# A change to a kernel

A Trainium2 kernel in raw Bass. Each change is traced through the code before it is run; then its result is given, and at the end why.

## The inputs

From the reference program:

~~~python
kernel_name = 'mk_xattn_ffn_d1_seqx_r8_1e18ba'
~~~

The reference program's inputs, by name, type and shape:

~~~text
x: float32 [4, 512, 128]
ctx_768: float32 [4, 77, 96]
L0_xattn_Wq: float32 [128, 128]
L0_xattn_bq: float32 [128]
L0_xattn_Wkv: float32 [256, 96]
L0_xattn_bkv: float32 [256]
L0_xattn_Wo: float32 [128, 128]
L0_xattn_bo: float32 [128]
L0_ffn_gate_w: float32 [8, 128]
L0_ffn_wg: float32 [8, 512, 128]
L0_ffn_wu: float32 [8, 512, 128]
L0_ffn_wd: float32 [8, 128, 512]
~~~

## The kernel

This version passes the check below. Parts that the changes do not touch are left out, as marked.

~~~python
from contextlib import ExitStack
import concourse.bass as bass
from concourse import mybir
ALU = mybir.AluOpType
ACT = mybir.ActivationFunctionType
F32 = mybir.dt.float32
F32R = mybir.dt.float32r
BF16 = mybir.dt.bfloat16
U32 = mybir.dt.uint32
X = mybir.AxisListType.X
P = 128
B, L, D = 4, 512, 128
LT = L // P
NT = B * LT
M, C = 77, 96
H, DH = 16, 8
G = 4
QD = H // G
E, I, TOPK = 8, 512, 2
IC = I // P
EPS = 1e-5
SCALE = float(DH) ** -0.5
ROW_HI, ROW_LO, ROW_KLO, ROW_MAX = 0, 8, 16, 24
SPAN = B * L + P
TILES = B * L * TOPK // P + E - 1
DUMMY = TILES - B * L * TOPK // P
ROWW = D + 2
RET = B * L * TOPK
LAST = TILES - 1
STAGED = 5
WARM = 24
def xattn_moe(nc, x, ctxT, wq, bq, wk, wv, wo, bo, gateT, wgu, wd, low, out):
    xg = nc.dram_tensor("xg", (E * SPAN + DUMMY * P, ROWW), F32, kind="Internal").ap()
    yr = nc.dram_tensor("yr", (RET + P, D), F32, kind="Internal").ap()
    with ExitStack() as ctx:
        def sb(name, shape, dt=F32):
            return ctx.enter_context(nc.sbuf_tensor(name, shape, dt))
        def sem(name):
            return ctx.enter_context(nc.semaphore(name))
# ... lines 40 to 48 left out
        wgu_s = sb("wgu_s", [D, STAGED, 2 * I])
        split = sb("split", [P, E, 2, 2 * I], F32R)
        whi, wlo = split[:, :, 0], split[:, :, 1]
        split_words = split[:].rearrange("p e n w -> p (e n w)")
        KS, KS_AT = QD * B * G * M, E * 2 * 2 * I - QD * B * G * M
        wd_s = sb("wd_s", [P, E, IC * D])
        ident = sb("ident", [P, P])
        before = sb("before", [P, P], BF16)
        ones = sb("ones", [P, P], BF16)
        negpow = sb("negpow", [P, LT])
# ... lines 59 to 63 left out
        mv1 = sb("mv1", [P, B, LT, 2])
        ve1 = sb("ve1", [P, B, LT])
# ... lines 66 to 69 left out
        Q_AT = 4
        qs = [split[:, Q_AT].rearrange("p n (i l) -> p (n i) l", l=L), sb("qs_odd", [P, QD, L], F32R)]
        kr = split_words[:, 0:QD * B * M].rearrange("p (n m) -> p n m", n=QD)
        ks = split_words[:, KS_AT:KS_AT + KS].rearrange("p (i b g m) -> p i b g m", i=QD, b=B, g=G)
        vp = sb("vp", [M, B, 2, 2, G, 32])
        nmx = sb("nmx", [P, 2, LT, G, QD])
        nmp = sb("nmp", [P, 2, LT, 2, G * QD], F32R)
        nmT = sb("nmT", [2 * H, 2, L], F32R)
        ER = 4
# ... lines 79 to 84 left out
        stat2 = sb("stat2", [P, LT, 6])
        mv2 = sb("mv2", [P, LT, 2])
        ve2 = sb("ve2", [P, LT])
        rstd2 = sb("rstd2", [P, LT])
        xs = sb("xs", [P, NT, TOPK, ROWW])
# ... lines 90 to 130 left out
        work = [ctx.enter_context(nc.psum_tensor(f"work{n}", [P, 512], F32)) for n in range(3)]
        opv = ctx.enter_context(nc.psum_tensor("opv", [P, 512], F32))
        st = ctx.enter_context(nc.psum_tensor("st", [P, G, 512], F32))
        hT_bank = [opv, work[2]]
        s_x = [sem(f"s_xin{b}") for b in range(B)]
        s_wk = sem("s_wk"); s_wq = sem("s_wq"); s_wvo = sem("s_wvo"); s_wgu = [sem(f"s_wgu{e}") for e in range(E)]; s_wd = sem("s_wd")
        s_id = sem("s_id"); s_cst = sem("s_cst"); s_pool = sem("s_pool")
        s_dve = sem("s_dve")
        s_stat1 = sem("s_stat1"); s_rstd1 = sem("s_rstd1"); s_xn = sem("s_xn"); s_xb = sem("s_xb")
        s_kps = sem("s_kps"); s_kr = sem("s_kr"); s_ksr = sem("s_ksr"); s_kz = sem("s_kz")
        s_ks = sem("s_ks"); s_ks2 = sem("s_ks2")
        s_vps = sem("s_vps"); s_vp = sem("s_vp")
        s_xT = sem("s_xT"); s_xnT = sem("s_xnT")
        s_q = sem("s_q"); s_qt = sem("s_qt"); s_qs = sem("s_qs")
        s_l = sem("s_l"); s_mx = sem("s_mx"); s_nt = sem("s_nt"); s_nmp = sem("s_nmp"); s_nm = sem("s_nm")
        s_nmd = [sem(f"s_nmd{n}") for n in range(2)]
        s_s = sem("s_s"); s_e = sem("s_e"); s_pv = sem("s_pv"); s_osb = sem("s_osb")
        s_ot = sem("s_ot"); s_an = sem("s_an"); s_at = sem("s_at"); s_anT = sem("s_anT")
        s_wo = sem("s_wo"); s_x2 = sem("s_x2"); s_stat2 = sem("s_stat2"); s_rstd2 = sem("s_rstd2")
        s_xs = sem("s_xs"); s_xs1 = sem("s_xs1"); s_x2t = sem("s_x2t"); s_x2T = sem("s_x2T")
        s_g = sem("s_g"); s_lg = sem("s_lg"); s_gap = sem("s_gap"); s_gexp = sem("s_gexp"); s_prob = sem("s_prob")
# ... lines 152 to 154 left out
        s_ld = [sem(f"s_ld{n}") for n in range(2)]
        s_meta = sem("s_meta")
        s_t = sem("s_t"); s_eT = sem("s_eT"); s_elo = sem("s_elo"); s_whi = sem("s_whi"); s_wlo = sem("s_wlo"); s_wlo2 = sem("s_wlo2"); s_gate = sem("s_gate"); s_up = sem("s_up")
        s_silu = sem("s_silu"); s_hid = sem("s_hid"); s_h = sem("s_h"); s_hT = sem("s_hT")
        s_d = sem("s_d"); s_y = sem("s_y")
        s_ret = [sem(f"s_ret{n}") for n in range(2)]
        s_yb = [sem(f"s_yb{n}") for n in range(B)]
        s_fin = sem("s_fin")
        PAIRS, EARLY = H // 2, 3
        split_at = dict(zip((3, 6, 7, 9, B * PAIRS - 6), range(Q_AT + 1)))
        ON_POOL = Q_AT
        def to_scores(b):
            return ([("X", b)] + [("Q", b, i) for i in range(QD)] +
                    [("R", b, lt, i) for lt in range(LT) for i in range(QD)] + [("T", b)])
        def from_values(b):
            return [[("O", b, 0)], [("O", b, 1)], [("A", b)], [("W", b)], [], [("Y", b)], [("G", b)], [("K", b)]]
        steps = [("M", 0), ("KP", 0), ("N", 0), ("KP", 1), ("KB", 0), ("KP", 2), ("KB", 1), ("KP", 3), ("KB", 2)]
        first = to_scores(0)
        steps += first[:2] + [("KB", 3)] + first[2:9] + [("M", 1)] + first[9:13] + [("N", 1)] + first[13:] + [("VP", 0)]
        queue = []
        for n in range(B * PAIRS + 1):
            b, j = divmod(n, PAIRS)
            if n < B * PAIRS:
                steps.append(("S", b, j))
            if n == 0 or (n + EARLY) % PAIRS == 0:
                nxt = (n + EARLY) // PAIRS + 1
                if nxt < B:
                    queue += to_scores(nxt)
            steps += queue[:3]
            queue = queue[3:]
            if n:
                steps.append(("V", (n - 1) // PAIRS, (n - 1) % PAIRS))
            if n in (1, 4):
                steps.append(("M", 2 + n // 4))
            if n in (2, 5):
                steps.append(("N", 2 + n // 4))
            if n in split_at:
                steps.append(("E", split_at[n]))
            if b and n < B * PAIRS:
                steps += from_values(b - 1)[j]
        steps += sum(from_values(B - 1), [])
        steps += [("E", e) for e in range(Q_AT + 1, E)]
        reader = {"X": (s_xnT, lambda b: b + 1), "Q": (s_qt, lambda b, i: QD * b + i + 1),
                  "R": (s_mx, lambda b, lt, i: NT * b + QD * lt + i + 1), "T": (s_nm, lambda b: b + 1),
                  "O": (s_an, lambda b, h: 2 * b + h + 1), "A": (s_anT, lambda b: b + 1),
                  "W": (s_x2, lambda b: b + 1), "Y": (s_x2T, lambda b: b + 1),
                  "G": (s_lg, lambda b: b + 1), "K": (s_pos, lambda b: b + 1)}
        uses = [s for s in steps if s[0] in reader]
        turn = {s: n for n, s in enumerate(uses)}
        def claim(eng, s):
            n = turn[s]
            if n >= 3:
                who, value = reader[uses[n - 3][0]]
                eng.wait_ge(who, value(*uses[n - 3][1:]))
            return work[n % 3]
        FIRST, STOP, UNROLL = 6, LAST, 4
        assert (STOP - FIRST) % UNROLL == 0 and UNROLL % 2 == 0
        def pipeline(eng, step):
            for t in range(-1, FIRST):
                step(t, t)
            with eng.Fori(0, (STOP - FIRST) // UNROLL) as i:
                for c in range(UNROLL):
                    step(UNROLL * i + FIRST + c, FIRST + c)
            for t in range(STOP, LAST + 3):
                step(t, t)
        def at_least(eng, s, value):
            if not isinstance(value, int) or value > 0:
                eng.wait_ge(s, value)
        block = ctx.enter_context(nc.Block())
        @block.sync
        def _(sp):
            def load_x(b):
                sp.dma_start(xb[:, b], x[b].rearrange("(t p) d -> p t d", p=P)).then_inc(s_x[b], 16)
            load_x(0)
            for dst, src in ((ctxT_s, ctxT), (wk_s, wk), (low_rows, low)):
                sp.dma_start(dst[:], src).then_inc(s_wk, 16)
            for dst, src in ((wq_s, wq), (bq_s, bq)):
                sp.dma_start(dst[:], src).then_inc(s_wq, 16)
            for b in range(1, B):
                load_x(b)
            for dst, src in ((wv_s, wv), (wo_s, wo), (bo_s, bo), (gateT_s, gateT)):
                sp.dma_start(dst[:], src).then_inc(s_wvo, 16)
            def load_wgu(e):
                sp.dma_start(wgu_s[:, e % STAGED, :], wgu[e]).then_inc(s_wgu[e], 16)
            for e in range(STAGED):
                load_wgu(e)
            for e in range(E):
                sp.dma_start(wd_s[:, e, :], wd[e]).then_inc(s_wd, 16)
            sp.wait_ge(s_pad, 1)
            sp.dma_start(xg[E * SPAN:E * SPAN + P * DUMMY, :].rearrange("(n p) w -> p n w", p=P),
                         padrow[:, None, :].to_broadcast([P, DUMMY, ROWW])).then_inc(s_padw, 16)
            for b in range(B):
                sp.wait_ge(s_nm, b + 1)
                for n in range(2):
                    sp.dma_start(qs[b % 2][ROW_MAX + n:P:32, :, :].bitcast(F32),
                                 nmT[H * n:H * n + H, b % 2, :].bitcast(F32)).then_inc(s_nmd[b % 2], 16)
                if b == 1:
                    for e in range(STAGED, E):
                        sp.wait_ge(s_wlo, e - STAGED + 1)
                        load_wgu(e)
            sp.wait_ge(s_tab, 1)
            for e in range(0, E, 2):
                at = sp.value_load(pad_at[0:1, e:e + 1], min_val=e * SPAN, max_val=e * SPAN + B * L)
                sp.dma_start(xg[bass.ds(at, P), :], padrow[:]).then_inc(s_padw, 16)
            sp.wait_ge(s_padw, 16 * (E + 1))
            sp.wait_ge(s_disp, 16 * NT * TOPK)
            blocks = xg.rearrange("(n p) w -> n p w", p=P)
            def load(t, c):
                blk = sp.value_load(tile_block[0:1, bass.ds(t, 1)], min_val=0, max_val=E * SPAN // P + DUMMY - 1)
                at_least(sp, s_t, t - 1)
                at_least(sp, s_meta, t - 1)
                sp.dma_start(xt[:, c % 2, :],
                             blocks[bass.ds(blk, 1)].rearrange("a p w -> (a p) w")).then_inc(s_ld[c % 2], 16)
            load(0, 0)
            load(1, 1)
            with sp.Fori(1, (TILES - 1) // 2) as i:
                for c in range(2):
                    load(2 * i + c, 2 + c)
            load(LAST, LAST)
            for n in range(2):
                sp.wait_ge(s_ret[n], 16 * ((TILES + 1 - n) // 2))
            for b in range(B):
                sp.dma_start(yb[:, LT * b:LT * b + LT].rearrange("p t k d -> p t (k d)"),
                             yr[TOPK * L * b:TOPK * L * (b + 1), :].rearrange("(t p k) d -> p t (k d)", p=P, k=TOPK)).then_inc(s_yb[b], 16)
            for b in range(B):
                sp.wait_ge(s_fin, 2 * b + 2)
                sp.dma_start(out[b].rearrange("(t p) d -> p t d", p=P), x2[:, b]).then_inc(s_out, 16)
            sp.wait_ge(s_out, 16 * B)
        @block.gpsimd
        def _(pool):
            pool.memset(ident[:], 0.0).then_inc(s_pool, 1)
            pool.memset(before[:], 1.0).then_inc(s_pool, 1)
            pool.wait_ge(s_pool, 1)
            pool.affine_select(out=ident[:], in_=ident[:], compare_op=ALU.not_equal, fill=1.0, base=0,
                               pattern=[[-1, P]], channel_multiplier=1).then_inc(s_id, 1)
            pool.memset(negpow[:], -0.5).then_inc(s_pool, 1)
            pool.memset(vp[:], 0.0).then_inc(s_pool, 1)
            done = 4
            def rstd_1(b):
                nonlocal done
                pool.wait_ge(s_stat1, b + 1)
                pool.tensor_scalar(ve1[:, b], mv1[:, b, :, 1], EPS, None, ALU.add).then_inc(s_pool, 1)
                done += 1
                pool.wait_ge(s_pool, done)
                pool.tensor_tensor(rstd1[:, b], ve1[:, b], negpow[:], ALU.pow).then_inc(s_rstd1, 1)
            rstd_1(0)
            for j in range(2):
                pool.memset(vp[:, :, :, j, :, 16 * j + DH:16 * j + DH + 1], 1.0).then_inc(s_cst, 1)
            pool.affine_select(out=before[:], in_=before[:], compare_op=ALU.is_gt, fill=0.0, base=0,
                               pattern=[[1, P]], channel_multiplier=-1).then_inc(s_cst, 1)
            pool.memset(ones[:], 1.0).then_inc(s_cst, 1)
            pool.iota(lane[:], [[1, E]], base=0, channel_multiplier=0,
                      allow_small_or_imprecise_dtypes=True).then_inc(s_cst, 1)
            pool.iota(head[:], [[SPAN, E]], base=0, channel_multiplier=0,
                      allow_small_or_imprecise_dtypes=True).then_inc(s_cst, 1)
            pool.iota(ret_row[:], [[TOPK * P, NT], [1, TOPK]], base=0, channel_multiplier=TOPK,
                      allow_small_or_imprecise_dtypes=True).then_inc(s_cst, 1)
            rstd_1(1)
            pool.memset(padrow[:], 0.0).then_inc(s_pool, 1)
            done += 1
            pool.wait_ge(s_pool, done)
            pool.iota(padrow[:, D + 1:D + 2], [[0, 1]], base=RET, channel_multiplier=1,
                      allow_small_or_imprecise_dtypes=True).then_inc(s_pad, 1)
# ... lines 318 to 320 left out
                      allow_small_or_imprecise_dtypes=True).then_inc(s_cst, 1)
            pool.iota(tile_no[:], [[1, TILES]], base=0, channel_multiplier=0,
                      allow_small_or_imprecise_dtypes=True).then_inc(s_cst, 1)
            pool.memset(one8[:], 1.0).then_inc(s_cst, 1)
            pool.wait_ge(s_wvo, 16 * 4)
            for b in range(B):
                if b >= 2:
                    rstd_1(b)
                pool.wait_ge(s_xn, b + 1)
                pool.tensor_tensor(xb[:, b], xb[:, b], bo_s[:, None, :].to_broadcast([P, LT, D]), ALU.add).then_inc(s_xb, 1)
                for e in ((), (), (0,), range(1, ON_POOL))[b]:
                    pool.wait_ge(s_whi, e + 1)
                    pool.tensor_tensor(wlo[:, e], wgu_s[:, e], whi[:, e].bitcast(F32), ALU.subtract).then_inc(s_wlo, 1)
            for b in range(B):
                pool.wait_ge(s_stat2, b + 1)
                pool.tensor_scalar(ve2[:], mv2[:, :, 1], EPS, None, ALU.add).then_inc(s_pool, 1)
                done += 1
                pool.wait_ge(s_pool, done)
                if b:
                    pool.wait_ge(s_xs, b)
                pool.tensor_tensor(rstd2[:], ve2[:], negpow[:], ALU.pow).then_inc(s_rstd2, 1)
                pool.wait_ge(s_xs, b + 1)
                pool.tensor_copy(xs[:, LT * b:LT * b + LT, 1, 0:D], xs[:, LT * b:LT * b + LT, 0, 0:D]).then_inc(s_pool, 1)
                done += 1
                pool.wait_ge(s_pool, done)
                pool.wait_ge(s_prob, b + 1)
                pool.wait_ge(s_row, b + 1)
                for t in range(LT * b, LT * b + LT):
                    for k in range(TOPK):
                        pool.indirect_dma_start(out=xg, out_offset=bass.IndirectOffsetOnAxis(ap=row[:, t, k:k + 1], axis=0),
                                                in_=xs[:, t, k, :], in_offset=None).then_inc(s_disp, 16)
            last_row = pool.to_reg(RET - 1)
            def step(t, c):
                if c >= 2:
                    pool.wait_ge(s_y, t - 1)
                    pool.nop(nofuse=True)
                    pool.indirect_dma_start(out=yr, out_offset=bass.IndirectOffsetOnAxis(ap=ridx[:, c % 2:c % 2 + 1], axis=0),
                                            in_=ysb[:, c % 2, :], in_offset=None,
                                            bounds_check=last_row, oob_is_err=False).then_inc(s_ret[c % 2], 16)
            pipeline(pool, step)
        @block.tensor
        def _(pe):
            pe.wait_ge(s_id, 1)
            for n in range(WARM):
                nc.tensor.transpose(work[0][:, 0:P], ident[:], ident[:])
            for s in steps:
                kind = s[0]
                b = s[1]
# ... lines 369 to 389 left out
                elif kind == "R":
                    lt, i = s[2], s[3]
                    pe.wait_ge(s_qs, QD * b + i + 1)
                    if b == 0:
                        pe.wait_ge(s_ks, 2 * (i + 1))
                        pe.wait_ge(s_ks2, 2 * (i + 1))
                    nc.tensor.matmul(w[:, 0:G * M], qs[b % 2][:, i, P * lt:P * lt + P],
                                     ks[:, i, b].rearrange("p g m -> p (g m)"), start=True, stop=True).then_inc(s_l, 1)
# ... lines 398 to 403 left out
                elif kind == "S":
                    n = PAIRS * b + s[2]
                    i = s[2] // 2
                    pe.wait_ge(s_nmd[b % 2], 32 * (b // 2 + 1))
                    if n >= 2:
                        pe.wait_ge(s_e, n - 1)
                    for g in range(2 * (n % 2), 2 * (n % 2) + 2):
                        last = nc.tensor.matmul(st[0:M, g, :], ks[:, i, b, g, :], qs[b % 2][:, i, :], start=True, stop=True)
                    last.then_inc(s_s, 1)
                elif kind == "V":
                    n = PAIRS * b + s[2]
                    i = s[2] // 2
                    pe.wait_ge(s_vp, 1)
                    if s[2] % (PAIRS // 2) == 0 and n:
                        pe.wait_ge(s_osb, n // (PAIRS // 2))
                    pe.wait_ge(s_e, n + 1)
                    for g in range(2 * (n % 2), 2 * (n % 2) + 2):
# ... lines 421 to 451 left out
                elif kind == "K":
# ... lines 453 to 462 left out
                    last.then_inc(s_rk, 1)
            pe.wait_ge(s_e, PAIRS * B)
            pe.wait_ge(s_osb, 2 * B)
            pe.wait_ge(s_pos, B)
            pe.wait_ge(s_wd, 16 * E)
            pe.wait_ge(s_wlo, ON_POOL)
            pe.wait_ge(s_wlo2, E - ON_POOL)
            pe.wait_ge(s_tab, 1)
            down_expert = [pe.alloc_register(f"down_expert{n}") for n in range(2)]
            expert = {}
            def step(t, c):
                if 0 <= c <= LAST:
                    e = pe.value_load(tile_expert[0:1, bass.ds(t, 1)], min_val=0, max_val=E - 1)
                    expert[c] = e
                    pe.wait_ge(s_elo, t + 1)
                    for n, done in ((0, s_gate), (1, s_up)):
                        whi_e, wlo_e = (w[:, bass.ds(e, 1), I * n:I * n + I].rearrange("p a n -> p (a n)") for w in (whi, wlo))
                        nc.tensor.matmul(st[:, 2 * n + c % 2, :], ehi[:, c % 2, :], whi_e, start=True, stop=False)
                        nc.tensor.matmul(st[:, 2 * n + c % 2, :], ehi[:, c % 2, :], wlo_e, start=False, stop=False)
                        nc.tensor.matmul(st[:, 2 * n + c % 2, :], elo[:, c % 2, :], whi_e, start=False, stop=True).then_inc(done, 1)
                if c + 1 <= LAST:
                    pe.wait_ge(s_ld[(c + 1) % 2], 8 * (t + 1 - (c + 1) % 2) + 16)
                    nc.tensor.transpose(work[0][:, 0:P], xt[:, (c + 1) % 2, 0:D], ident[:]).then_inc(s_t, 1)
                if 1 <= c <= LAST + 1:
                    pe.wait_ge(s_hid, t)
                    for n in range(IC):
                        last = nc.tensor.transpose(hT_bank[(c + 1) % 2][:, P * n:P * n + P], hid[:, (c + 1) % 2, P * n:P * n + P], ident[:])
                    last.then_inc(s_h, 1)
                if c >= 2:
                    if isinstance(t, int) and STOP <= c < STOP + 2:
                        down_e = pe.value_load(tile_expert[0:1, t - 2:t - 1], min_val=0, max_val=E - 1)
                    elif not isinstance(t, int) and c < FIRST + 2:
                        down_e = bass.RuntimeValue.of_register_unchecked(down_expert[c % 2], min_val=0, max_val=E - 1)
                    else:
                        down_e = expert[c - 2]
                    pe.wait_ge(s_hT, t - 1)
                    at_least(pe, s_y, t - 2)
                    for n in range(IC):
                        last = nc.tensor.matmul(work[1][:, 0:D], hT[:, c % 2, P * n:P * n + P],
                                                wd_s[:, bass.ds(down_e, 1), D * n:D * n + D].rearrange("p a n -> p (a n)"),
                                                start=(n == 0), stop=(n == IC - 1))
                    last.then_inc(s_d, 1)
                if c in (FIRST - 2, FIRST - 1, FIRST + UNROLL - 2, FIRST + UNROLL - 1):
                    pe.reg_mov(down_expert[c % 2], e)
            pipeline(pe, step)
        @block.scalar
        def _(act):
            for s in steps:
                kind = s[0]
                b = s[1]
                w = work[turn[s] % 3] if s in turn else None
                if kind == "KP":
                    i = s[1]
                    act.wait_ge(s_kps, i + 1)
                    nc.scalar.copy(kr[:, i, :], st[:, i, 0:B * M]).then_inc(s_kr, 1)
                elif kind == "KB":
                    i = s[1]
                    act.wait_ge(s_kz, i + 1)
                    act.wait_ge(s_ksr, i + 1)
                    for g in range(2, G):
                        r = slice(32 * g, 32 * g + 32)
                        nc.scalar.copy(ks[r, i, :, g, :], kr[r, i, :].bitcast(F32).rearrange("p (b m) -> p b m", b=B)).then_inc(s_ks2, 1)
                elif kind == "VP":
                    act.wait_ge(s_vps, 1)
                    act.wait_ge(s_cst, 2)
                    for hf in range(2):
                        for j in range(2):
                            last = nc.scalar.copy(vp[:, :, hf, j, :, 16 * j:16 * j + DH],
                                                  opv[0:M, :].rearrange("m (b q g d) -> m b q g d", b=B, q=QD, g=G)[:, :, 2 * hf + j])
                    last.then_inc(s_vp, 1)
                elif kind == "E":
                    act.wait_ge(s_wgu[b], 16)
                    if b == 0:
                        act.wait_ge(s_ks, 2 * QD)
                        act.wait_ge(s_ks2, 2 * QD)
                    elif b == Q_AT:
                        act.wait_ge(s_s, PAIRS * (B - 1))
                    elif b > Q_AT:
                        act.wait_ge(s_s, PAIRS * B)
                    nc.scalar.copy(whi[:, b], wgu_s[:, b % STAGED]).then_inc(s_whi, 1)
                elif kind == "X":
                    act.wait_ge(s_xT, b + 1)
                    if b >= 2:
                        act.wait_ge(s_q, QD * (b - 1))
                    nc.scalar.copy(xnT[:, b % 2, :], w[:]).then_inc(s_xnT, 1)
                elif kind == "T":
                    act.wait_ge(s_nt, b + 1)
                    if b >= 2:
                        act.wait_ge(s_nmd[b % 2], 32 * (b // 2))
                    nc.scalar.copy(nmT[:, b % 2, :], w[0:2 * H, :]).then_inc(s_nm, 1)
                elif kind == "Q":
                    i = s[2]
                    n = QD * b + i
                    act.wait_ge(s_q, n + 1)
                    if n >= 2:
# ... lines 558 to 560 left out
                elif kind == "S":
                    n = PAIRS * b + s[2]
                    act.wait_ge(s_s, n + 1)
                    if n >= ER:
                        act.wait_ge(s_pv, n - ER + 1)
                    nc.scalar.activation(ex[:, n % ER], st[0:M, 2 * (n % 2):2 * (n % 2) + 2, :], ACT.Exp, scale=SCALE).then_inc(s_e, 1)
                elif kind == "V" and s[2] % (PAIRS // 2) == PAIRS // 2 - 1:
                    hf = s[2] // (PAIRS // 2)
                    act.wait_ge(s_pv, PAIRS * b + s[2] + 1)
                    if b:
                        act.wait_ge(s_ot, 2 * (b - 1) + hf + 1)
                    nc.scalar.copy(osb[:, hf, :], opv[:]).then_inc(s_osb, 1)
                elif kind == "A":
                    act.wait_ge(s_at, b + 1)
                    if b:
                        act.wait_ge(s_wo, b)
                    nc.scalar.copy(anT[:], w[:]).then_inc(s_anT, 1)
                elif kind == "Y":
                    act.wait_ge(s_x2t, b + 1)
                    if b:
                        act.wait_ge(s_g, b)
                    nc.scalar.copy(x2T[:], w[:]).then_inc(s_x2T, 1)
                elif kind == "G":
                    act.wait_ge(s_gap, b + 1)
                    nc.scalar.activation(gexp[:], gap[:], ACT.Exp).then_inc(s_gexp, 1)
            act.wait_ge(s_pad, 1)
            nc.scalar.activation(warm[:], padrow[:, 0:1], ACT.Silu).then_inc(s_warm, 1)
            act.wait_ge(s_tab, 1)
            for e in range(1, E, 2):
                at = act.value_load(pad_at[0:1, e:e + 1], min_val=e * SPAN, max_val=e * SPAN + B * L)
                act.dma_start(xg[bass.ds(at, P), :], padrow[:]).then_inc(s_padw, 16)
            def step(t, c):
                if 0 <= c <= LAST:
                    act.wait_ge(s_gate, t + 1)
                    at_least(act, s_hid, t - 1)
                    nc.scalar.activation(sg[:, c % 2, :], st[:, c % 2, :], ACT.Silu).then_inc(s_silu, 1)
                if c + 1 <= LAST:
                    act.wait_ge(s_t, t + 2)
                    at_least(act, s_up, t)
                    nc.scalar.copy(ehi[:, (c + 1) % 2, :], work[0][:, 0:P]).then_inc(s_eT, 1)
                if 1 <= c <= LAST + 1:
                    act.wait_ge(s_h, t)
                    at_least(act, s_d, t - 2)
                    nc.scalar.copy(hT[:, (c + 1) % 2, :], hT_bank[(c + 1) % 2][:]).then_inc(s_hT, 1)
            pipeline(act, step)
        @block.vector
        def _(dve):
            chain = [0]
            def link(ins):
                chain[0] += 1
                ins.then_inc(s_dve, 1)
                dve.wait_ge(s_dve, chain[0])
            V = nc.vector
            def stats1(b):
                dve.wait_ge(s_x[b], 16)
                for t in range(LT):
                    ins = V.bn_stats(stat[:, t, :], xb[:, b, t, :])
                link(ins)
                for t in range(LT):
                    ins = V.bn_aggr(mv1[:, b, t, :], stat[:, t, :])
                ins.then_inc(s_stat1, 1)
            def norm1(b):
                dve.wait_ge(s_stat1, b + 1)
                dve.wait_ge(s_rstd1, b + 1)
                for t in range(LT):
                    ins = V.tensor_scalar(xn[:, b, t, :], xb[:, b, t, :], mv1[:, b, t, 0:1], rstd1[:, b, t:t + 1],
                                          ALU.subtract, ALU.mult)
                ins.then_inc(s_xn, 1)
            for i in range(QD):
                V.memset(ks[:, i].rearrange("p b g m -> p (b g m)").bitcast(F32), 0.0).then_inc(s_kz, 1)
            for s in steps:
                kind = s[0]
                b = s[1]
                w = work[turn[s] % 3] if s in turn else None
                if kind == "M":
                    stats1(b)
                elif kind == "N":
                    norm1(b)
                elif kind == "E" and b >= ON_POOL:
                    dve.wait_ge(s_whi, b + 1)
                    V.tensor_tensor(wlo[:, b], wgu_s[:, b % STAGED], whi[:, b].bitcast(F32), ALU.subtract).then_inc(s_wlo2, 1)
                elif kind == "KP":
                    i = s[1]
                    dve.wait_ge(s_kr, i + 1)
                    dve.wait_ge(s_wk, 16 * 3)
                    V.scalar_tensor_tensor(kr[:, i, :], kr[:, i, :].bitcast(F32), k_lo, st[:, i, 0:B * M],
                                           ALU.mult, ALU.add).then_inc(s_ksr, 1)
                elif kind == "KB":
                    i = s[1]
                    dve.wait_ge(s_kz, i + 1)
                    dve.wait_ge(s_ksr, i + 1)
                    for g in range(2):
                        r = slice(32 * g, 32 * g + 32)
                        V.tensor_copy(ks[r, i, :, g, :], kr[r, i, :].bitcast(F32).rearrange("p (b m) -> p b m", b=B)).then_inc(s_ks, 1)
                elif kind == "Q":
                    n = QD * b + s[2]
                    dve.wait_ge(s_qt, n + 1)
                    if b >= 2:
                        dve.wait_ge(s_s, PAIRS * (b - 2) + 2 * s[2] + 2)
                    V.scalar_tensor_tensor(qs[b % 2][:, s[2], :], qr[:, n % 2, :].bitcast(F32), q_lo,
                                           qt[:, n % 2, :], ALU.mult, ALU.add).then_inc(s_qs, 1)
                elif kind == "R":
                    lt, i = s[2], s[3]
                    n = NT * b + QD * lt + i
                    dve.wait_ge(s_l, n + 1)
                    V.tensor_reduce(nmx[:, b % 2, lt, :, i], w[:, 0:G * M].rearrange("p (g m) -> p g m", g=G),
                                    X, ALU.max, negate=True).then_inc(s_mx, 1)
                elif kind == "T":
                    m = nmx[:, b % 2].rearrange("p t g i -> p t (g i)")
                    dve.wait_ge(s_mx, NT * (b + 1))
                    link(V.tensor_copy(nmp[:, b % 2, :, 0], m))
                    V.tensor_tensor(nmp[:, b % 2, :, 1], m, nmp[:, b % 2, :, 0].bitcast(F32), ALU.subtract).then_inc(s_nmp, 1)
                elif kind == "O":
                    hf = s[2]
                    dve.wait_ge(s_ot, 2 * b + hf + 1)
                    if b and hf == 0:
                        dve.wait_ge(s_at, b)
                    o = w[:].rearrange("p (t h c) -> p t h c", t=LT, h=2 * G)
                    link(V.reciprocal(rd[:, hf], o[:, :, :, DH]))
                    V.tensor_tensor(an[:, :, hf], o[:, :, :, 0:DH],
                                    rd[:, hf][:, :, :, None].to_broadcast([P, LT, 2 * G, DH]), ALU.mult).then_inc(s_an, 1)
                elif kind == "W":
                    dve.wait_ge(s_wo, b + 1)
                    dve.wait_ge(s_xb, b + 1)
                    V.tensor_tensor(x2[:, b], w[:].rearrange("p (t d) -> p t d", t=LT), xb[:, b], ALU.add).then_inc(s_x2, 1)
                    dve.wait_ge(s_x2, b + 1)
                    for t in range(LT):
                        ins = V.bn_stats(stat2[:, t, :], x2[:, b, t, :])
                    link(ins)
                    for t in range(LT):
                        ins = V.bn_aggr(mv2[:, t, :], stat2[:, t, :])
                    ins.then_inc(s_stat2, 1)
                elif kind == "Y":
                    dve.wait_ge(s_rstd2, b + 1)
                    dve.wait_ge(s_stat2, b + 1)
                    for t in range(LT):
                        ins = V.tensor_scalar(xs[:, LT * b + t, 0, 0:D], x2[:, b, t, :], mv2[:, t, 0:1], rstd2[:, t:t + 1],
                                              ALU.subtract, ALU.mult)
                    ins.then_inc(s_xs, 1)
                elif kind == "G":
                    dve.wait_ge(s_g, b + 1)
                    if b == 0:
                        dve.wait_ge(s_cst, 11)
                    V.tensor_copy(lg[:], w[:, 0:LT * E].rearrange("p (t e) -> p t e", t=LT)).then_inc(s_lg, 1)
                    dve.wait_ge(s_lg, b + 1)
                    for t in range(LT):
                        ins = V.max(top[:, t, :], lg[:, t, :])
                    link(ins)
                    if b:
                        dve.wait_ge(s_gexp, b)
                    V.tensor_tensor(gap[:], top[:, :, 1], top[:, :, 0], ALU.subtract).then_inc(s_gap, 1)
                    for t in range(LT):
                        ins = V.max_index(topi[:, t, :], top[:, t, :], lg[:, t, :])
                    link(ins)
                    link(V.tensor_copy(topf[:], topi[:, :, 0:TOPK]))
                    for k in range(TOPK):
                        ins = V.tensor_tensor(pick[:, k], topf[:, :, k:k + 1].to_broadcast([P, LT, E]),
                                              lane[:, None, :].to_broadcast([P, LT, E]), ALU.is_equal)
                    link(ins)
                    V.tensor_tensor(chosen[:], pick[:, 0], pick[:, 1], ALU.add).then_inc(s_chosen, 1)
                    dve.wait_ge(s_gexp, b + 1)
                    link(V.tensor_scalar(gden[:], gexp[:], 1.0, None, ALU.add))
                    tb = slice(LT * b, LT * b + LT)
                    link(V.reciprocal(xs[:, tb, 0, D], gden[:]))
                    V.tensor_tensor(xs[:, tb, 1, D], gexp[:], xs[:, tb, 0, D], ALU.mult)
                    V.tensor_copy(xs[:, tb, :, D + 1], ret_row[:, tb, :]).then_inc(s_prob, 1)
                elif kind == "K":
                    tb = slice(LT * b, LT * b + LT)
                    dve.wait_ge(s_rk, b + 1)
                    link(V.tensor_tensor(pos[:], w[:, 0:LT * E].rearrange("p (t e) -> p t e", t=LT),
                                         head[:, None, :].to_broadcast([P, LT, E]), ALU.add))
                    V.tensor_tensor(head[:], head[:], w[:, LT * E:LT * E + E], ALU.add).then_inc(s_pos, 1)
                    for k in range(TOPK):
                        ins = V.tensor_tensor(posk[:, k], pick[:, k], pos[:], ALU.mult)
                    link(ins)
                    for k in range(TOPK):
                        ins = V.tensor_reduce(rowf[:, k], posk[:, k], X, ALU.add)
                    link(ins)
                    V.tensor_copy(row[:, tb, :], rowf[:].rearrange("p k t -> p t k")).then_inc(s_row, 1)
            link(V.tensor_tensor(count[:], head[0:1, :], base[0:1, :], ALU.subtract))
            link(V.tensor_tensor(more[:], count[:, :, None].to_broadcast([1, E, NT]),
                                 steps128[:, None, :].to_broadcast([1, E, NT]), ALU.is_gt))
            link(V.tensor_reduce(ntile[:], more[:], X, ALU.add))
            V.tensor_scalar(skip[:], ntile[:], -1.0, float(SPAN // P), ALU.mult, ALU.add)
            link(V.tensor_tensor_scan(tile_end[:], one8[:], ntile[:], 0.0, ALU.mult, ALU.add))
            link(V.tensor_tensor(ended[:], tile_end[:, None, :].to_broadcast([1, TILES, E]),
                                 tile_no[:, :, None].to_broadcast([1, TILES, E]), ALU.is_le))
            V.tensor_reduce(expf[:], ended[:], X, ALU.add)
            link(V.tensor_tensor(skipped[:], ended[:], skip[:, None, :].to_broadcast([1, TILES, E]), ALU.mult))
            link(V.tensor_reduce(blkf[:], skipped[:], X, ALU.add))
            V.tensor_copy(pad_at[:], head[0:1, :])
            V.tensor_scalar(tile_expert[:], expf[:], float(E - 1), None, ALU.min)
            V.tensor_tensor(tile_block[:], blkf[:], tile_no[:], ALU.add).then_inc(s_tab, 1)
            def step(t, c):
                if c + 1 <= LAST:
                    dve.wait_ge(s_eT, t + 2)
                    at_least(dve, s_up, t)
                    V.tensor_tensor(elo[:, (c + 1) % 2, :], work[0][:, 0:P], ehi[:, (c + 1) % 2, :].bitcast(F32), ALU.subtract).then_inc(s_elo, 1)
                if 0 <= c <= LAST:
                    dve.wait_ge(s_silu, t + 1)
                    dve.wait_ge(s_up, t + 1)
                    at_least(dve, s_h, t - 1)
                    V.tensor_tensor(hid[:, c % 2, :], st[:, 2 + c % 2, :], sg[:, c % 2, :], ALU.mult).then_inc(s_hid, 1)
                if c >= 2:
                    dve.wait_ge(s_d, t - 1)
                    at_least(dve, s_ret[c % 2], 8 * (t - 2 - c % 2))
                    dve.wait_ge(s_meta, t - 1)
                    V.tensor_copy(ridx[:, c % 2:c % 2 + 1], meta[:, bass.ds(t - 2, 1), 1])
                    V.tensor_scalar(ysb[:, c % 2, :], work[1][:, 0:D], meta[:, bass.ds(t - 2, 1), 0], None, ALU.mult).then_inc(s_y, 1)
                if c + 1 <= LAST:
                    dve.wait_ge(s_ld[(c + 1) % 2], 8 * (t + 1 - (c + 1) % 2) + 16)
                    V.tensor_copy(meta[:, bass.ds(t + 1, 1), :].rearrange("p a w -> p (a w)"), xt[:, (c + 1) % 2, D:D + 2]).then_inc(s_meta, 1)
            pipeline(dve, step)
            for b in range(B):
                dve.wait_ge(s_yb[b], 16)
                for k in range(TOPK):
                    V.tensor_tensor(x2[:, b], x2[:, b], yb[:, LT * b:LT * b + LT, k, :], ALU.add).then_inc(s_fin, 1)
                    dve.wait_ge(s_fin, 2 * b + k + 1)
def _layout(inputs):
    import numpy as np
    f = np.float32
# ... lines 782 to 786 left out
    Wkv, bkv = np.asarray(inputs["L0_xattn_Wkv"]), np.asarray(inputs["L0_xattn_bkv"])
    wq = np.zeros((D, QD, P), f); bqs = np.zeros((P, QD), f)
    wk = np.zeros((C + 1, QD, P), f); wv = np.zeros((C + 1, D), f)
    for h in range(H):
        i, g = divmod(h, G)
# ... lines 792 to 816 left out
    wdT = np.ascontiguousarray(wd.transpose(0, 2, 1).reshape(E, IC, P, D).transpose(0, 2, 1, 3).reshape(E, P, IC * D))
    return dict(x=x, ctxT=ctxT, wq=wq, bq=bqs, wk=wk, wv=wv, wo=wo, bo=bo, gateT=gateT, wgu=wgu, wd=wdT, low=low)
def kernel(**inputs):
    import concourse.bacc as _bacc
    from concourse.bass_utils import run_bass_kernel_spmd as _run
    nc = _bacc.Bacc("TRN2", target_bir_lowering=False, num_devices=1)
    arrays = _layout(inputs)
    args = {n: nc.dram_tensor(n + "_dram", a.shape, F32, kind="ExternalInput").ap() for n, a in arrays.items()}
    out = nc.dram_tensor("out_dram", (B, L, D), F32, kind="ExternalOutput").ap()
    xattn_moe(nc, out=out, **args)
    r = _run(nc, [{n + "_dram": a for n, a in arrays.items()}], core_ids=[0])
    return r.results[0]["out_dram"]
~~~

## The check

Each version is built for the chip and then run in the instruction-level simulator with its race detector on. The run must end, and the outputs must be finite and agree with the reference within bounds. A version can fail by a data race, a semaphore race, a deadlock, NaN or inf, wrong values, a read of memory that it has not written, or a refusal by the build. The simulator fills memory that was never written with NaN and refuses most reads of bytes that still belong to an earlier tile. The race detector takes semaphore waits and drains, with what follows from them, as order. Queue order serves between TensorE's matmuls and transposes, except in the row-tile case below; on another engine it does not order a compute instruction's write after an earlier compute instruction's read, whatever the distance. It also counts as data races, when nothing orders them, two engines on one PSUM bank and 32-partition quadrant, reads included; two matmuls from different row tiles of one tiling mode into one bank and quadrant; and two Pool instructions in which different Q7 cores both read or both write the same 16 partitions, the cores being counted from each operand's start partition. A wait on an engine's compute instruction covers its earlier compute instructions. Most reads of SBUF or PSUM bytes last written under another tensor's name are refused, padding included.

## Change 1, to the kernel above

~~~diff
--- before.py
+++ after.py
@@ -167,7 +167,7 @@
             return ([("X", b)] + [("Q", b, i) for i in range(QD)] +
                     [("R", b, lt, i) for lt in range(LT) for i in range(QD)] + [("T", b)])
         def from_values(b):
-            return [[("O", b, 0)], [("O", b, 1)], [("A", b)], [("W", b)], [], [("Y", b)], [("G", b)], [("K", b)]]
+            return [[("O", b, 1)], [("A", b)], [("W", b)], [("Y", b)], [("G", b)], [("K", b)], [], []]
         steps = [("M", 0), ("KP", 0), ("N", 0), ("KP", 1), ("KB", 0), ("KP", 2), ("KB", 1), ("KP", 3), ("KB", 2)]
         first = to_scores(0)
         steps += first[:2] + [("KB", 3)] + first[2:9] + [("M", 1)] + first[9:13] + [("N", 1)] + first[13:] + [("VP", 0)]
@@ -190,10 +190,12 @@
                 steps.append(("N", 2 + n // 4))
             if n in split_at:
                 steps.append(("E", split_at[n]))
+            if n < B * PAIRS and j == 5:
+                steps.append(("O", b, 0))
             if b and n < B * PAIRS:
                 steps += from_values(b - 1)[j]
         steps += sum(from_values(B - 1), [])
-        steps += [("E", e) for e in range(Q_AT + 1, E)]
+        late = [("E", e) for e in range(Q_AT + 1, E)]
         reader = {"X": (s_xnT, lambda b: b + 1), "Q": (s_qt, lambda b, i: QD * b + i + 1),
                   "R": (s_mx, lambda b, lt, i: NT * b + QD * lt + i + 1), "T": (s_nm, lambda b: b + 1),
                   "O": (s_an, lambda b, h: 2 * b + h + 1), "A": (s_anT, lambda b: b + 1),
@@ -291,13 +293,11 @@
             pool.memset(vp[:], 0.0).then_inc(s_pool, 1)
             done = 4
             def rstd_1(b):
-                nonlocal done
                 pool.wait_ge(s_stat1, b + 1)
-                pool.tensor_scalar(ve1[:, b], mv1[:, b, :, 1], EPS, None, ALU.add).then_inc(s_pool, 1)
-                done += 1
-                pool.wait_ge(s_pool, done)
                 pool.tensor_tensor(rstd1[:, b], ve1[:, b], negpow[:], ALU.pow).then_inc(s_rstd1, 1)
+            pool.wait_ge(s_pool, 3)
             rstd_1(0)
+            pool.wait_ge(s_pool, done)
             for j in range(2):
                 pool.memset(vp[:, :, :, j, :, 16 * j + DH:16 * j + DH + 1], 1.0).then_inc(s_cst, 1)
             pool.affine_select(out=before[:], in_=before[:], compare_op=ALU.is_gt, fill=0.0, base=0,
@@ -333,9 +333,6 @@
                     pool.tensor_tensor(wlo[:, e], wgu_s[:, e], whi[:, e].bitcast(F32), ALU.subtract).then_inc(s_wlo, 1)
             for b in range(B):
                 pool.wait_ge(s_stat2, b + 1)
-                pool.tensor_scalar(ve2[:], mv2[:, :, 1], EPS, None, ALU.add).then_inc(s_pool, 1)
-                done += 1
-                pool.wait_ge(s_pool, done)
                 if b:
                     pool.wait_ge(s_xs, b)
                 pool.tensor_tensor(rstd2[:], ve2[:], negpow[:], ALU.pow).then_inc(s_rstd2, 1)
@@ -507,6 +504,16 @@
             pipeline(pe, step)
         @block.scalar
         def _(act):
+            def high_part(e):
+                act.wait_ge(s_wgu[e], 16)
+                if e == 0:
+                    act.wait_ge(s_ks, 2 * QD)
+                    act.wait_ge(s_ks2, 2 * QD)
+                elif e == Q_AT:
+                    act.wait_ge(s_s, PAIRS * (B - 1))
+                elif e > Q_AT:
+                    act.wait_ge(s_s, PAIRS * B)
+                nc.scalar.copy(whi[:, e], wgu_s[:, e % STAGED]).then_inc(s_whi, 1)
             for s in steps:
                 kind = s[0]
                 b = s[1]
@@ -531,15 +538,7 @@
                                                   opv[0:M, :].rearrange("m (b q g d) -> m b q g d", b=B, q=QD, g=G)[:, :, 2 * hf + j])
                     last.then_inc(s_vp, 1)
                 elif kind == "E":
-                    act.wait_ge(s_wgu[b], 16)
-                    if b == 0:
-                        act.wait_ge(s_ks, 2 * QD)
-                        act.wait_ge(s_ks2, 2 * QD)
-                    elif b == Q_AT:
-                        act.wait_ge(s_s, PAIRS * (B - 1))
-                    elif b > Q_AT:
-                        act.wait_ge(s_s, PAIRS * B)
-                    nc.scalar.copy(whi[:, b], wgu_s[:, b % STAGED]).then_inc(s_whi, 1)
+                    high_part(b)
                 elif kind == "X":
                     act.wait_ge(s_xT, b + 1)
                     if b >= 2:
@@ -583,6 +582,8 @@
                 elif kind == "G":
                     act.wait_ge(s_gap, b + 1)
                     nc.scalar.activation(gexp[:], gap[:], ACT.Exp).then_inc(s_gexp, 1)
+            for s in late:
+                high_part(s[1])
             act.wait_ge(s_pad, 1)
             nc.scalar.activation(warm[:], padrow[:, 0:1], ACT.Silu).then_inc(s_warm, 1)
             act.wait_ge(s_tab, 1)
@@ -618,7 +619,8 @@
                 link(ins)
                 for t in range(LT):
                     ins = V.bn_aggr(mv1[:, b, t, :], stat[:, t, :])
-                ins.then_inc(s_stat1, 1)
+                link(ins)
+                V.tensor_scalar(ve1[:, b], mv1[:, b, :, 1], EPS, None, ALU.add).then_inc(s_stat1, 1)
             def norm1(b):
                 dve.wait_ge(s_stat1, b + 1)
                 dve.wait_ge(s_rstd1, b + 1)
@@ -626,6 +628,9 @@
                     ins = V.tensor_scalar(xn[:, b, t, :], xb[:, b, t, :], mv1[:, b, t, 0:1], rstd1[:, b, t:t + 1],
                                           ALU.subtract, ALU.mult)
                 ins.then_inc(s_xn, 1)
+            def low_part(e):
+                dve.wait_ge(s_whi, e + 1)
+                V.tensor_tensor(wlo[:, e], wgu_s[:, e % STAGED], whi[:, e].bitcast(F32), ALU.subtract).then_inc(s_wlo2, 1)
             for i in range(QD):
                 V.memset(ks[:, i].rearrange("p b g m -> p (b g m)").bitcast(F32), 0.0).then_inc(s_kz, 1)
             for s in steps:
@@ -637,8 +642,7 @@
                 elif kind == "N":
                     norm1(b)
                 elif kind == "E" and b >= ON_POOL:
-                    dve.wait_ge(s_whi, b + 1)
-                    V.tensor_tensor(wlo[:, b], wgu_s[:, b % STAGED], whi[:, b].bitcast(F32), ALU.subtract).then_inc(s_wlo2, 1)
+                    low_part(b)
                 elif kind == "KP":
                     i = s[1]
                     dve.wait_ge(s_kr, i + 1)
@@ -689,7 +693,10 @@
                     link(ins)
                     for t in range(LT):
                         ins = V.bn_aggr(mv2[:, t, :], stat2[:, t, :])
-                    ins.then_inc(s_stat2, 1)
+                    link(ins)
+                    if b:
+                        dve.wait_ge(s_rstd2, b)
+                    V.tensor_scalar(ve2[:], mv2[:, :, 1], EPS, None, ALU.add).then_inc(s_stat2, 1)
                 elif kind == "Y":
                     dve.wait_ge(s_rstd2, b + 1)
                     dve.wait_ge(s_stat2, b + 1)
@@ -751,6 +758,8 @@
             V.tensor_copy(pad_at[:], head[0:1, :])
             V.tensor_scalar(tile_expert[:], expf[:], float(E - 1), None, ALU.min)
             V.tensor_tensor(tile_block[:], blkf[:], tile_no[:], ALU.add).then_inc(s_tab, 1)
+            for s in late:
+                low_part(s[1])
             def step(t, c):
                 if c + 1 <= LAST:
                     dve.wait_ge(s_eT, t + 2)
~~~

### Trace

1. The diff, in order.
- `from_values`: `O(b,0)` leaves, and the other steps move up: O1, A, W, Y, G, K at j = 0..5. This touches turns of the `work` ring.
- Loop: `O(b,0)` is added at j = 5 of its own batch. It touches `osb`, `an`, `rd`, `s_ot`, `s_an`.
- `late` holds E5..E7, out of `steps`.
- Pool `rstd_1`: the add on `ve1` and its `s_pool` wait go; `wait_ge(s_pool, 3)` and `wait_ge(s_pool, done)` come.
- Pool second loop: the add on `ve2` and its wait go.
- ACT: `high_part`, same body, also called for `late` after the steps.
- DVE: `ve1` is written in `stats1`, `ve2` in W with a wait on `s_rstd2`; `low_part` runs for `late` after `s_tab`.

2. Step order. At n the list takes S(n), three from the queue, V(n-1), M/N/E, `O(b,0)` if j = 5, then `from_values(b-1)[j]`. For b = 0: V(0,3) at n = 4, O(0,0) at n = 5, V(0,7) and O(0,1) at n = 8, A(0) at 9, W(0) at 10, Y(0) at 11, G(0) at 12, K(0) at 13 after O(1,0). For b = 3: O(3,0) at n = 29, and at n = 32 V(3,7), followed by `sum(from_values(B - 1), [])` with O(3,1) to K(3). Every `O` appears once and h = 0 comes before h = 1, so `2 * b + h + 1` still matches the order of `s_an`.

3. Is `osb[:, 0]` ready at O(b,0)? ACT copies it at V with `s[2] % 4 == 3`, that is V(b,3) in slot j = 4, raising `s_osb` to 2b+1. That precedes O(b,0). The PE branch for `O` is left out, so its wait value is not visible; ACT's own `act.wait_ge(s_ot, 2 * (b - 1) + hf + 1)` treats the halves separately. That ACT wait: V(1,3) needs `s_ot` 1, from n = 5; V(1,7) needs 2, from n = 8. Both lie earlier in the list, so the overwrites of `osb` stay guarded.

4. Does O(b,0) overwrite `an` while A(b-1) reads it? DVE has `if b and hf == 0: dve.wait_ge(s_at, b)`. O(1,0) at n = 13 needs `s_at` 1, from A(0) at n = 9. O(1,1) writes later on the same queue behind that wait. For `rd`, the `link` on `reciprocal` orders the next read, and any rewrite lies behind later links. No race and no cycle.

5. The `work` ring. `turn` is recomputed from the new list, and every engine uses `work[turn[s] % 3]`. PE waits for the reader of use n-3, with a value that depends only on the step. At n = 13 the order is O(1,0) then K(0), with sems `s_an` and `s_pos`, separate counters each raised by DVE. K raises `s_pos` on the second read of the bank, and `link` covers the first. The final reuse of `work` by the pipeline stands behind `pe.wait_ge(s_pos, B)`; K(3) is still the last use, and a wait on a DVE instruction covers the earlier DVE ones.

6. Does Y moved earlier lock with Pool? Y(0) at n = 11 waits `s_rstd2` 1. Pool must first leave its first loop: `s_xn` 4 (N(3), n = 5) and `s_whi` 4 (E3, n = 9). Then it takes `s_stat2` 1 from W(0), n = 10. All precede n = 11. For Y(1) at n = 19, Pool must pass `s_xs` 1, `s_prob` 1 (n = 12), `s_row` 1 (n = 13), and `s_stat2` 2 (n = 18). For b = 3, Y(3) in the tail needs `s_row` 3 from K(2) at n = 29. No cycle.

7. Shared statistics between batches. G(b) rewrites `pick` and `chosen` after K(b-1), which waits `s_rk`: G(1) is at n = 20, K(0) at 13. `x2T` keeps `act.wait_ge(s_g, b)` and `anT` keeps `act.wait_ge(s_wo, b)`.

8. Pool start. Increments of `s_pool`: ident 1, before 2, negpow 3, vp 4. `wait_ge(s_pool, 3)` covers `negpow`. Could vp's increment stand in for negpow's? Both come from one engine, and the Trainium skill (PSUM page) calls the GpSimdE queue strict FIFO; its GPSIMD page warns that cores can run ahead, but says an instruction's completion joins all eight cores. The standing `wait_ge(s_pool, 1)` with `before` in flight has the same shape. Next, the 1.0 memsets overwrite `vp` after its zero memset, and the `affine_select` reads `before`: the new `pool.wait_ge(s_pool, done)` with done = 4 covers both.

9. Later `s_pool` counts. The padrow memset is increment 5, with done = 5, so `iota` into `padrow` is ordered. The copies of `xs` give 6, 7, 8, 9 with done likewise. `done` is still local to the Pool function and `rstd_1` no longer assigns it, so dropping `nonlocal` is sound. Lines 318 to 320 are left out; the visible tail raises `s_cst`.

10. `ve1`. DVE: `link(ins)` on the last `bn_aggr` makes `mv1[:, b]` complete, then `tensor_scalar` writes `ve1[:, b]` with `s_stat1`. Pool waits `s_stat1` b+1 before the pow. Each b has its own slice, so there is no overwrite. The form matches `gden`'s `V.tensor_scalar(..., 1.0, None, ALU.add)`, with [P, 4] on both sides in SBUF. `norm1` waits on `s_stat1` and `s_rstd1`.

11. `ve2`, one buffer for four batches. W(1) could overwrite it while Pool's pow(0) reads: `dve.wait_ge(s_rstd2, b)` with b = 1 requires that pow complete. Is that wait satisfiable? Y(0) on DVE already waited for 1. Next, `rstd2` rewritten by Pool at b = 1 against Y(0)'s read: `pool.wait_ge(s_xs, b)` remains. `mv2` rewritten in W(1) against Y(0)'s read: the `link` on `bn_stats` of W(1) covers earlier DVE work. And `mv2` into the add is behind `link(ins)`.

12. The removed Pool waits on `done` stood before the pows. In the second loop, pow's inputs are now `ve2` (through `s_stat2`) and `negpow`, waited for at the start. The `xs` copy keeps its own wait before the scatters.

13. Late experts. `high_part(5)` waits `s_wgu[5]` and `s_s` 32. `ks` covers words 11456 to 16383 of `split`, inside experts 5 to 7 (10240 on); its last readers are the S matmuls up to `s_s` 32, with the R matmuls earlier on PE. `low_part(e)` waits `s_whi` e+1, hence also `s_s` 32 and the load of slot e % 5 = 0, 1, 2. No later load replaces those slots.

14. Does `low_part` after `s_tab` deadlock? ACT runs `high_part` 5..7 before its `act.wait_ge(s_tab, 1)`, and DVE raises `s_tab` without needing them. PE waits `s_wlo2` 4 (E4, then three late ones) before the pipeline. DVE finishes `low_part` before its first `s_eT` wait. SP's loads 5..7 need `s_wlo` 1..3 from Pool's first loop. Everything is reachable.

15. Weighing. No fault follows from the printed lines. The riskiest new access is the DVE write of the single `ve2` against Pool's pow, closed by `dve.wait_ge(s_rstd2, b)`; the remaining doubt is the unseen PE branch for `O`, if it waited for both halves. The arithmetic is unchanged apart from the engine of an add. The forecast is that the version passes.

Verdict before the run: it passes the check (chance of passing: 88 in 100).

### Result

The version passed the check.

## Why change 1 passed

A near version failed with a data race:

~~~text
RaceCondition: Single-core race (core 0)
READ(negpow) without proper synchronization with prior op WRITE(negpow) which is Pool instruction #9, but this READ is only synchronized with Pool instructions through #5.
Prior Instruction I-277 :  PL Memset out=[dt.float32@negpow_set:[[4, 128], [1, 4]]] mode=Const constant=3204448256  update:S[s_pool]++1
Current Instruction I-280 :  PL TensorTensor wait:S[s_stat1]>=1 out=[dt.float32@rstd1_set:[[16, 128], [1, 4]]] in=[dt.float32@ve1_set:[[16, 128], [1, 4]], dt.float32@negpow_set:[[4, 128], [1, 4]]] op=AluOpType.pow  update:S[s_rstd1]++1
~~~

From that version to this one:

~~~diff
--- before.py
+++ after.py
@@ -296,5 +296,7 @@
                 pool.wait_ge(s_stat1, b + 1)
                 pool.tensor_tensor(rstd1[:, b], ve1[:, b], negpow[:], ALU.pow).then_inc(s_rstd1, 1)
+            pool.wait_ge(s_pool, 3)
             rstd_1(0)
+            pool.wait_ge(s_pool, done)
             for j in range(2):
                 pool.memset(vp[:, :, :, j, :, 16 * j + DH:16 * j + DH + 1], 1.0).then_inc(s_cst, 1)
@@ -503,14 +505,14 @@
         @block.scalar
         def _(act):
-            def high_part(b):
-                act.wait_ge(s_wgu[b], 16)
-                if b == 0:
+            def high_part(e):
+                act.wait_ge(s_wgu[e], 16)
+                if e == 0:
                     act.wait_ge(s_ks, 2 * QD)
                     act.wait_ge(s_ks2, 2 * QD)
-                elif b == Q_AT:
+                elif e == Q_AT:
                     act.wait_ge(s_s, PAIRS * (B - 1))
-                elif b > Q_AT:
+                elif e > Q_AT:
                     act.wait_ge(s_s, PAIRS * B)
-                nc.scalar.copy(whi[:, b], wgu_s[:, b % STAGED]).then_inc(s_whi, 1)
+                nc.scalar.copy(whi[:, e], wgu_s[:, e % STAGED]).then_inc(s_whi, 1)
             for s in steps:
                 kind = s[0]
~~~

The easiest place to break is Pool's first pow. The old `rstd_1` waited on `s_pool` after the add on `ve1`: for batch 0 that was count 5, so it also covered the memsets of `negpow` (third increment) and `vp` (fourth). The change moves the add to DVE and drops that wait. `s_stat1` then orders `ve1`, but no Pool memset.

The near version has neither new wait. Its message names WRITE(negpow), I-277, against the pow I-280, which waits only for `S[s_stat1]>=1`. In the passing version `pool.wait_ge(s_pool, 3)` stands before `rstd_1(0)` and covers that memset. `pool.wait_ge(s_pool, done)`, with `done` 4, then covers the zeroing of `vp` before the 1.0 memsets, and `before` ahead of its `affine_select`. A version with only the first wait was not run.

The deciding rule comes from the message and the check: a Pool read after a Pool write of the same bytes needs a wait or an explicit drain that covers the write. The GPSIMD page states the chip hazard for partitions that a different core wrote. Here both operands start at partition 0, so the message asks for more than that page does.

The other moved work holds too: `dve.wait_ge(s_rstd2, b)` keeps DVE from rewriting the single `ve2` under Pool's pow.

The trace in hindsight. The forecast was right. Step 8 decided it: increments 1 to 4 on `s_pool`, the wait for 3 before the first pow, the wait for 4 before the rewrites of `vp` and `before`. Step 11 closed the reuse of `ve2`. Step 15 ranked `ve2` as the riskiest access, while the near run broke at `negpow`, which step 8 had already closed. Step 3 left the PE branch for `O` open, step 5 took the PE claims from `claim` and the left-out branches, and step 9 passed over left-out Pool lines. The pass settles the doubt about `O` for the simulator: the early `O` steps neither hang nor race there.

To carry over. When an instruction and its wait move from Pool to another engine, list every earlier Pool write that the wait also covered, constants such as `negpow` included, and find the wait that now covers each one before its first read or rewrite.
